# A change to a kernel

A Trainium2 kernel in Tile. Each change is traced through the code before it is run; then its result is given, and at the end why.

## The inputs

From the reference program:

~~~python
kernel_name = 'mk_gnn_preln_d2_gnn_r8_4cfd62'
~~~

The reference program's inputs, by name, type and shape:

~~~text
x: float32 [6250, 128]
src: int32 [200000]
dst: int32 [200000]
edge_attr_64: float32 [200000, 64]
edge_weight: float32 [200000]
L0_gnn_We1: float32 [64, 128]
L0_gnn_be1: float32 [128]
L0_gnn_We2: float32 [128, 128]
L0_gnn_be2: float32 [128]
L0_gnn_Wt: float32 [1, 128]
L0_gnn_bt: float32 [128]
L0_gnn_Wn1: float32 [256, 128]
L0_gnn_bn1: float32 [128]
L0_gnn_Wn2: float32 [128, 128]
L0_gnn_bn2: float32 [128]
L1_gnn_W1: float32 [128, 128]
L1_gnn_b1: float32 [128]
L1_gnn_W2: float32 [128, 128]
L1_gnn_b2: float32 [128]
~~~

## The kernel

This version passes the check below. Parts that the changes do not touch are left out, as marked.

~~~python
import math
from contextlib import ExitStack
import concourse.bass as bass
import concourse.tile as tile
from concourse import mybir
F32 = mybir.dt.float32
F16 = mybir.dt.float16
I32 = mybir.dt.int32
U8 = mybir.dt.uint8
AF = mybir.ActivationFunctionType
OP = mybir.AluOpType
AX = mybir.AxisListType
PSUM = bass.MemoryType.PSUM
DRAM = bass.MemoryType.DRAM
P = 128
GT = 4
# ... lines 17 to 28 left out
EARLY = 300
# ... lines 30 to 35 left out
class Piece:
    def __init__(self, lo, hi, groups, wmax):
        self.lo, self.hi, self.groups, self.wmax = lo, hi, groups, wmax
        self.next_lo = None
class Plan:
    def __init__(self, n_nodes, n_edges):
# ... lines 42 to 45 left out
        self.NG = len(self.groups)
        self.wmax = max(w for _, _, w in self.groups)
        limit = int(KEEP * ET)
        early = min(EARLY, limit // 3)
        blocks, cur, used, t = [], [], 0, 0
        while True:
            n = 1
            while n < 8 and r(t, n + 1) <= CAP:
                n += 1
            w = r(t, n)
            if used + w > SE:
                left, o = SE - used, 0
                for i, (t0, n0, w0) in enumerate(cur):
                    w1 = w0 + left // len(cur) + (1 if len(cur) - i <= left % len(cur) else 0)
                    cur[i] = (t0, n0, w1, o)
                    o += w1
                blocks.append(cur)
                cur, used = [], 0
                if t >= early:
                    break
            cur.append((t, n, w))
# ... lines 67 to 69 left out
        self.ND = sum(len(b) for b in blocks)
        while t < limit:
            b0, cur = t, []
            while True:
                n = 1
                while n < 8 and r(t, n + 1) <= CAP:
                    n += 1
                w = r(t, n)
                if cur and self.span(b0, t - b0) + 1 + w > SW:
                    break
                cur.append((t, n, w, None))
                t += n
            blocks.append(cur)
        self.TA = t
        self.blocks = blocks
        self.agroups = [(t, n, w) for b in blocks for t, n, w, _ in b]
        self.NA = len(self.agroups)
        self.awmax = max(w for _, _, w in self.agroups)
# ... lines 88 to 90 left out
        self.p0 = self.pieces(self.groups, [int(c * self.NG) for c in CUTS])
        self.p0[-1].next_lo = top
        self.pb = self.pieces(self.bgroups, [int(c * self.NBG) for c in CUTS_B])
        self.pb[-1].next_lo = top
# ... lines 95 to 100 left out
        self.pb[0].hi = max(self.pb[0].hi, self.CA)
        assert self.CA <= self.pb[0].next_lo and self.NE > 0 and self.NE < len(blocks)
        self.runs = (self.width_runs(self.groups, LC), self.width_runs(self.agroups + self.bgroups, LC))
        self.o_a = self.NG
# ... lines 105 to 127 left out
    def pieces(self, groups, cuts):
        cuts = sorted({0, len(groups)} | {c for c in cuts if 0 < c < len(groups)})
        out = []
        for c0, c1 in zip(cuts[:-1], cuts[1:]):
# ... lines 132 to 134 left out
            w = max(w for _, _, w in groups[c0:c1])
            hi = int(m) + d + w
            if out and lo <= out[-1].lo:
                q = out[-1]
                q.groups, q.hi, q.wmax = (q.groups[0], c1), max(hi, q.hi), max(w, q.wmax)
                continue
            out.append(Piece(lo, hi, (c0, c1), w))
        for p, q in zip(out[:-1], out[1:]):
            p.next_lo = q.lo
            q.hi = max(q.hi, p.hi)
        return out
    def tables(self):
# ... lines 147 to 150 left out
        lim = np.array([[w - 1 for _, _, w in self.runs[0] + self.runs[1]]], np.float32)
        regs = np.zeros((4, self.NRP), np.float32)
        regs[2], regs[3] = -self.n_nodes, self.n_nodes
        for o, ps in ((0, self.p0), (self.o_b, self.pb)):
            for p in ps:
                i, j = p.groups
                regs[0, o + i:o + j] = p.lo
                regs[1, o + i:o + j] = p.hi - p.wmax - p.lo
# ... lines 159 to 170 left out
    def bases(self, dst):
        import numpy as np
        first = dst[::P]
        rows = np.zeros((3, self.ET), np.int32)
# ... lines 175 to 181 left out
        for o, gs in ((0, self.groups), (self.o_a, self.agroups), (self.o_b, self.bgroups)):
            for i, (t, _, _) in enumerate(gs):
# ... lines 184 to 196 left out
def build(tc, a, out, n_nodes, n_edges):
    nc = tc.nc
    pl = Plan(n_nodes, n_edges)
    NT = (n_nodes + P - 1) // P
    NTF = n_nodes // P
    NREM = n_nodes - NTF * P
    ET, NG, NA, NBG, TA = pl.ET, pl.NG, pl.NA, pl.NBG, pl.TA
# ... lines 204 to 211 left out
    NBL = len(pl.blocks)
    HB = (NT + 1) // 2
    ONE = 512 // NT
    with ExitStack() as ctx:
        consts = ctx.enter_context(tc.tile_pool(name="consts", bufs=1))
        dram = ctx.enter_context(tc.tile_pool(name="dram", bufs=1, space=DRAM))
        gtab = dram.tile([n_nodes, 3 * 64], F32, name="gtab")
        htab = dram.tile([n_nodes, 2 * P], F16, name="htab")
        x1d = dram.tile([n_nodes, P], F32, name="x1d")
        wide = [SE if i < pl.NE else SW for i in range(NBL)]
        cnt = [dram.tile([P, NT * wide[i]], F16 if i < pl.NE else U8, name=f"cnt{i}") for i in range(NBL)]
        part = [dram.tile([P, SW], F32, name=f"part{i}") for i in range(NBL)]
        XB = [0] * NBL
# ... lines 225 to 243 left out
        NI = max(512, NT * AW)
# ... lines 245 to 256 left out
        mx = consts.tile([P, sum(NRUN)], F32, name="mx")
        mn = consts.tile([P, 2 * NLC + 2], F32, name="mn")
        keep = consts.tile([P, 1], F32, name="keep")
        most = consts.tile([1, NT], F32, name="most")
# ... lines 261 to 263 left out
        def lead(bp):
            cuts = [0] + list(range(NG, NR, 400)) + [NR]
            wid = max(b - a for a, b in zip(cuts[:-1], cuts[1:]))
            for c0, c1 in zip(cuts[:-1], cuts[1:]):
# ... lines 268 to 273 left out
                if c0 == 0:
                    kb = keys(bp, 0)
                    next(kb)
# ... lines 277 to 311 left out
        def keys(bp, c):
# ... lines 313 to 337 left out
            while u < t0 + m:
                w = width[u]
                e = u
                while e < t0 + m and width[e] == w:
# ... lines 342 to 359 left out
        def fits(bp, t0, t1):
            r = 0
            for i, d in enumerate((dl, dl2)):
                for u, n, _ in pl.runs[i]:
# ... lines 364 to 376 left out
        def verdict(bp, bps):
            lim = bp.tile([P, sum(NRUN)], F32, name="lim")
            nc.sync.dma_start(lim, row_ap(a["lim_rows"], 0, P, sum(NRUN)))
# ... lines 380 to 400 left out
        def stats(pool, x4, k, mv, rows=P):
            st = pool.tile([P, 4, 6], F32, name="stat")
            for j in range(k):
                nc.vector.bn_stats(st[:rows, j], x4[:rows, j])
                nc.vector.bn_aggr(mv[:rows, j], st[:rows, j])
        def normal(h4, x4, k, rs, nm, o, rows=P):
            for j in range(k):
                nc.scalar.activation(h4[:rows, j], x4[:rows, j], AF.Relu,
                                     bias=nm[:rows, o + j:o + j + 1], scale=rs[:rows, o + j:o + j + 1])
        def node_chunks(a0, a1):
            res, s = [], a0
            while s < a1:
                if s == NTF:
                    res.append((s, 1, NREM))
                    s += 1
                else:
                    k = min(4, min(a1, NTF) - s)
                    res.append((s, k, P))
                    s += k
            return res
        def rows_of(ap, s, k, rows):
            if rows == P:
                return ap[s * P:(s + k) * P, :].rearrange("(j p) c -> p j c", p=P)
            return ap[s * P:s * P + rows, :].rearrange("(j p) c -> p j c", j=1)
        def nodes_in(wp, pp, hv):
            chunks = node_chunks(0, NT)
            nch = len(chunks)
            batches, c = [], 0
            for n in (1,) + (2,) * nch:
                if c < nch:
                    batches.append(chunks[c:c + n])
# ... lines 432 to 434 left out
            def fetch(b):
                for s, k, rows in b:
                    x4 = wp.tile([P, 4, P], F32, name="x4", bufs=nch)
                    nc.sync.dma_start(x4[:rows, :k], rows_of(a["x"], s, k, rows))
                    xs[s] = x4
            def roots(b, mv):
                k, rows = 4 * (len(b) - 1) + b[-1][1], b[0][2]
                v, w, y, u, nm = (wp.tile([P, 8], F32, name=f"nt{i}")[:rows, :k] for i in range(5))
                for i, (s, _, _) in enumerate(b):
                    rsnm[s] = (y, nm, 4 * i)
                if batches.index(b) % 2 == 0 or b is batches[1]:
# ... lines 446 to 452 left out
                for _ in range(3):
# ... lines 454 to 459 left out
            def moments(b, mv):
# ... lines 461 to 463 left out
                todo = [(4 * i + j, xs[s][:rows, j], rows) for i, (s, k, rows) in enumerate(b) for j in range(k)]
                for i in range(len(todo) + 2):
                    if i < len(todo):
                        o, x, rows = todo[i]
                        yield nc.vector.bn_stats(st[:rows, o], x)
                    if i >= 2:
                        o, x, rows = todo[i - 2]
                        yield nc.vector.bn_aggr(mv[:rows, o], st[:rows, o])
            def norms():
                prev = iter(())
                for b in batches + [None]:
                    if b is not None:
# ... lines 476 to 480 left out
                    while live:
                        for it in list(live):
                            if next(it, it) is it:
                                live.remove(it)
                    yield 1
                    if b is not None:
                        prev = roots(b, mv)
            def apply(s, k, rows):
                rs, nm, o = rsnm[s]
                x4 = xs[s]
                for j in range(k):
                    h, r, m = hv[:rows, s + j], rs[:rows, o + j:o + j + 1], nm[:rows, o + j:o + j + 1]
                    if j == 3 and s > 4 and s % 8 == 0:
                        nc.vector.tensor_scalar(h, x4[:rows, j], r, m, op0=OP.mult, op1=OP.add)
                        nc.vector.tensor_scalar(h, h, 0.0, None, op0=OP.max)
                    else:
                        nc.scalar.activation(h, x4[:rows, j], AF.Relu, bias=m, scale=r)
# ... lines 498 to 508 left out
            def store(s, k, rows):
# ... lines 510 to 512 left out
                nc.sync.dma_start(rows_of(gtab, s, k, rows), g4[:rows, :k])
# ... lines 514 to 520 left out
            next(nit)
            next(nit)
            for c in range(nch + 3):
                if c < nch:
                    apply(*chunks[c])
                if c % 2 == 0:
                    next(nit, None)
                if 0 <= c - 1 < nch:
                    turn(*chunks[c - 1])
                    copy(*chunks[c - 1])
                if 0 <= c - 2 < nch:
                    prod(*chunks[c - 2])
                    store(*chunks[c - 2])
                yield 1
        def gather(dst, tab, idx):
            nc.gpsimd.indirect_dma_start(
                out=dst, out_offset=None, in_=tab,
                in_offset=bass.IndirectOffsetOnAxis(ap=idx, axis=0))
        def onehot(dst, w, cols, at=0):
            k = cols.shape[1]
            nc.vector.tensor_tensor(out=dst, in0=iotah[:, None, at:at + w].to_broadcast([P, k, w]),
                                    in1=cols[:, :, None].to_broadcast([P, k, w]), op=OP.is_equal)
        def newton(v, y, u, nm, mv):
            yield nc.vector.tensor_scalar(v, mv[..., 1], EPS, None, op0=OP.add)
            yield nc.vector.tensor_scalar(y.bitcast(I32), v.bitcast(I32), -0.5, float(0x5F3759DF),
                                          op0=OP.mult, op1=OP.add)
            for _ in range(3):
                yield nc.vector.scalar_tensor_tensor(u, y, -0.5, y, op0=OP.mult, op1=OP.mult)
# ... lines 549 to 554 stand in the diff
        def mid_chunk(wp, pp, get, s, k, rows, h2, tag, q, x4=None):
            hl = h2[:, s:s + k]
            if x4 is None:
                x4 = wp.tile([P, 4, P], F32, name="xm")
                nc.sync.dma_start(x4[:rows, :k], rows_of(a["x"], s, k, rows))
                yield "d"
                yield "d"
                yield "v"
                add_h(x4, s, k, rows, h2)
            st = wp.tile([P, 4, 6], F32, name="stm")
            mv = wp.tile([P, 4, 2], F32, name="mvm")
            for j0 in range(0, k, 2):
                j1 = min(j0 + 2, k)
                yield "p"
                pn = pp.tile([P, 2, P], F32, name="pn", tag=tag)
                for j in range(j0, j1):
                    c = (s + j) * P
# ... lines 572 to 578 stand in the diff
            for j in range(k):
                yield "v"
                nc.vector.bn_aggr(mv[:rows, j], st[:rows, j])
            y, nm = (wp.tile([P, 4], F32, name=f"nm{i}") for i in range(2))
            v, u = (wp.tile([P, 4], F32, name=f"nv{i}") for i in range(2))
            yield "v"
            for _ in newton(*(t[:rows, :k] for t in (v, y, u, nm)), mv[:rows, :k]):
                yield "v"
            h4 = wp.tile([P, 4, P], F32, name="h4b")
            for j in range(k):
                yield "a"
                nc.scalar.activation(h4[:rows, j], x4[:rows, j], AF.Relu,
                                     bias=nm[:rows, j:j + 1], scale=y[:rows, j:j + 1])
            yield "v"
# ... lines 593 to 600 stand in the diff
                nc.vector.tensor_reduce(most[:, s:s + 1], get(1, c, e - c)[0:1], AX.X, OP.max)
        def out_chunk(wp, pp, cols, s, k, rows, h2, xt=None):
            n = (k - 1) * P + rows
            if xt is None:
                x4 = wp.tile([P, 4, P], F32, name="xo")
                nc.sync.dma_start(x4[:rows, :k], rows_of(x1d, s, k, rows))
            else:
                x4 = xt[1][:, s - xt[0]:s - xt[0] + k]
            pt = pp.tile([P, 4, P], F32, name="pt3", tag="o1")
            for j in range(k):
                for i in range(2):
                    nc.tensor.matmul(pt[:, j, :rows], h2[:rows, s + j, i], identh[:rows, :rows],
                                     start=(i == 0), stop=(i == 1))
            yield k * 0.107
# ... lines 615 to 631 left out
            nc.vector.scalar_tensor_tensor(y2[:rows, :k], y[:rows, :k], 0.0, x4[:rows, :k],
                                           op0=OP.max, op1=OP.add)
            nc.sync.dma_start(rows_of(out, s, k, rows), y2[:rows, :k])
        def regs(engine, i, k, top):
            _, vals = nc.values_load_multi_w_load_instructions(
# ... lines 637 to 640 left out
        def edges_main(h2, late):
            with ExitStack() as c2:
# ... lines 643 to 646 left out
                mp = c2.enter_context(tc.tile_pool(name="emid", bufs=2))
                pA = c2.enter_context(tc.tile_pool(name="epA", bufs=1, space=PSUM))
                pK = c2.enter_context(tc.tile_pool(name="epK", bufs=1, space=PSUM))
                c2.enter_context(tc.manual_schedule())
                ld, st, todo = {}, {}, []
                asz = max(p.hi - p.lo for p in pl.p0)
                cur = {}
                clear = []
                def ready_piece(i):
                    p = pl.p0[i]
                    k = pl.p0[i - 1].hi - p.lo if i else 0
                    t = ap.tile([P, 2, asz], F32, name="acc")
                    cur["next"] = t
                    for part in range(2):
                        for c in range(k, p.hi - p.lo, 256):
                            e = min(c + 256, p.hi - p.lo)
                            clear.append(lambda part=part, c=c, e=e: nc.vector.memset(t[:, part, c:e], 0.0))
                def open_piece(i):
                    while clear:
                        clear.pop(0)()
                    p, t = pl.p0[i], cur["next"]
                    if i:
                        q, old = pl.p0[i - 1], cur["acc"]
                        k = q.hi - p.lo
                        nc.vector.tensor_copy(t[:, :, 0:k], old[:, :, p.lo - q.lo:p.lo - q.lo + k])
                    cur.update(i=i, acc=t)
# ... lines 673 to 679 stand in the diff
                    e = lp.tile([64, LD * GT * P], F32, name="ea")
                    nc.sync.dma_start(e[:, 0:c1 - c0], a["eaT"][:, c0:c1])
                    tb = lp.tile([P, LD * GT * P], F32, name="tb")
                    nc.sync.dma_start(tb[:, 0:c1 - c0], row_ap(a["ew"], c0, P, c1 - c0))
                    ld[L] = (e, tb)
                def fetch(g):
                    t0, k, w = groups[g]
                    G4 = gp.tile([P, GT, 192], F32, name="G4")
                    for t in range(t0, t0 + k):
                        gather(G4[:, t - t0], gtab, srcT[:, t:t + 1])
                    st[g] = dict(G4=G4, n=k * P, k=k, w=w, t0=t0)
                def gate(g):
                    d = st[g]
# ... lines 693 to 697 left out
                def first(g):
# ... lines 699 to 702 left out
                    d["p1"] = pA.tile([P, GT * P], F32, name="p1", tag="p1")
# ... lines 704 to 709 left out
                def second(g):
                    d = st[g]
                    n = d["n"]
                    p = pA.tile([P, GT * P], F32, name="pb2")
# ... lines 714 to 726 left out
                LAST = int(UNTIL * NG)
                G3 = min(t for t, _, w in pl.agroups[pl.ND:] + [(TA, 0, NT)] if w > ONE) // GT
                def ring():
                    turn["at"] = (turn["at"] + 1) % (3 if FIRST * NG - 4 < cur["g"] < G3 else 4)
# ... lines 731 to 734 left out
                def blk_of(b):
# ... lines 736 to 738 left out
                    return r.rearrange("p (x w) -> p x w", x=NT)
                def one_hots(g):
                    t0, k, _ = groups[g]
# ... lines 742 to 744 left out
                    for t in range(t0, t0 + k):
                        w = tile_of[t][4]
                        n = NT * w
# ... lines 748 to 751 left out
                    if tile_of[t0 + k - 1][1] >= pl.ND - 1:
                        C = wp.tile([P, GT, NT], F16, name="C", bufs=3)
                        onehot(C[:, :k], NT, key2[:, t0:t0 + k], 1)
# ... lines 755 to 757 left out
                def count(g, j):
                    if not 0 <= g < NG or j >= groups[g][1] or groups[g][0] + j >= TA:
# ... lines 760 to 767 left out
                    xm = NT if w <= ONE else HB
                    parts = [(0, xm)] + ([(xm, NT)] if xm < NT else [])
                    if t == t0:
                        kst["ps"] = [ring() for _ in parts]
                    ps = kst["ps"]
                    last = t == t0 + n - 1
                    for c, (x0, x1) in enumerate(parts):
                        nc.tensor.matmul(ps[c][:, :(x1 - x0) * w], obs[t], R[:, x0 * w:x1 * w],
                                         start=(t == t0), stop=(last and not (dense and t == t0)))
                        if dense and t == t0:
                            nc.tensor.matmul(
                                ps[c][:, :(x1 - x0) * w].rearrange("p (x w) -> p x w", w=w)[:, :, 0],
                                obs[t - 1], hot[t - 1][1][:, x0:x1], start=False, stop=last)
# ... lines 781 to 795 left out
                    for (x0, x1), q in zip(parts, ps):
                        nc.scalar.activation(
                            blk[:, x0:x1, at], q[:, :(x1 - x0) * w].rearrange("p (x w) -> p x w", w=w), AF.Copy)
                    if kst["i"] == len(pl.blocks[b]):
                        for c in range(8):
                            stores.append((b, blk, NT * c // 8, NT * (c + 1) // 8))
                stores = []
                def store():
                    if stores:
                        b, blk, x0, x1 = stores.pop(0)
                        nc.sync.dma_start(cnt[b][:, x0 * wide[b]:x1 * wide[b]],
                                          blk[:, x0:x1].rearrange("p x w -> p (x w)"))
                def ready():
                    return min([c[2] for c in active] + [c[1] for c in todo] + [pl.p0[cur["i"]].lo // P])
                def early():
                    for b in range(pl.NE, NBL):
                        while b >= kst["b"] or any(x[0] == b for x in stores):
                            yield 0
                        xe = min(ready(), (LAST - cur["g"] - 4) // EVERY)
                        if xe < 4:
                            return
                        p = banks[3][:, 0:SW]
                        prev = None
                        for x in range(xe + 1):
                            if x < xe:
                                if x % 4 == 0:
                                    n = min(4, xe - x)
                                    u = wp.tile([P, 4, SW], U8, name="eu")
                                    nc.sync.dma_start(u[:, 0:n].rearrange("p x w -> p (x w)"),
                                                      cnt[b][:, x * SW:(x + n) * SW])
                                    if x == 0:
                                        yield 1
                                f = wp.tile([P, SW], F16, name="ef16")
                                if x % 2:
                                    nc.vector.tensor_copy(f, u[:, x % 4])
                                else:
                                    nc.scalar.activation(f, u[:, x % 4], AF.Copy)
                            if prev is not None:
                                for i in range(2):
                                    nc.tensor.matmul(p, h2[:, x - 1, i], prev, start=(x == 1 and i == 0),
                                                     stop=(x == xe and i == 1))
                            prev = f
                            yield 1
                        t = wp.tile([P, SW], F32, name="part")
                        nc.scalar.activation(t, p, AF.Copy)
                        nc.sync.dma_start(part[b], t)
                        XB[b] = xe
                def again():
                    n = MORE * SW
                    slots = []
                    for r in raws[1:]:
                        for o in range(0, NT * SW - 3 * n + 1, 3 * n):
# ... lines 848 to 850 left out
                    def ahead():
                        for b in range(pl.NE, NBL):
                            if XB[b]:
                                continue
                            if cur["last"]:
                                return
                            x1 = min(ready(), NTF)
                            for x in range(0, x1, MORE):
                                yield b, x, min(x + MORE, x1), x1
                    src = ahead()
                    LA, LW = len(slots) - 2, 2
                    k, p = 0, None
                    while True:
                        while len(plan) < k + LA:
                            c = next(src, None)
                            if c is None:
                                break
                            plan.append(c)
                            b, x0, x1, _ = c
                            t, _ = slots[(len(plan) - 1) % len(slots)]
                            nc.sync.dma_start(t[:, 0:x1 - x0].rearrange("p x w -> p (x w)"),
                                              cnt[b][:, x0 * SW:x1 * SW])
                            if len(plan) > LA:
                                break
                        for i in ([k + LW] if k else range(LW + 1)):
                            if i < len(plan):
                                b, x0, x1, _ = plan[i]
                                t, f = slots[i % len(slots)]
                                m = 2 if cur["end"] else 1
                                if m:
                                    nc.vector.tensor_copy(f[:, 0], t[:, 0])
                                if x1 - x0 > m:
                                    nc.scalar.activation(f[:, m:x1 - x0], t[:, m:x1 - x0], AF.Copy)
                        if k == len(plan):
                            return
                        b, x0, x1, xe = plan[k]
                        if x0 == 0:
                            p = banks[b % 2][:, 0:SW]
                        f = slots[k % len(slots)][1]
                        for x in range(x0, x1):
                            for i in range(2):
                                nc.tensor.matmul(p, h2[:, x, i], f[:, x - x0], start=(x == 0 and i == 0),
                                                 stop=(x + 1 == xe and i == 1))
                        XB[b] = x1
                        k += 1
                        if x1 == xe:
                            t = wp.tile([P, SW], F32, name="part")
                            nc.scalar.activation(t, p, AF.Copy)
                            nc.sync.dma_start(part[b], t)
                        yield x1 == xe
                def mix(g, j0):
                    if not 0 <= g < NG:
                        return
                    d = st[g]
                    if j0 == 0:
                        d["pz"] = pA.tile([P, GT, P], F32, name="pz")
# ... lines 907 to 914 left out
                def act(g):
                    d = st[g]
                    k = d["k"]
                    d["hi"] = wp.tile([P, GT, P], F16, name="hi")
                    nc.scalar.activation(d["hi"][:, :k], d["z"][:, :k], AF.Relu)
                def low(g):
                    d = st[g]
                    k = d["k"]
                    d["lo"] = wp.tile([P, GT, P], F16, name="lo")
                    nc.vector.scalar_tensor_tensor(d["lo"][:, :k], d["z"][:, :k], 0.0, d["hi"][:, :k],
# ... lines 925 to 930 left out
                def seg(g):
                    d = st[g]
                    k, w = d["k"], d["w"]
                    p = pA.tile([P, 2, WMAX], F32, name="ps", tag="ps")
                    for j in range(k):
                        nc.tensor.matmul(p[:, 0, :w], d["hi"][:, j], d["S"][:, j, :w],
                                         start=(j == 0), stop=False)
                        nc.tensor.matmul(p[:, 0, :w], d["lo"][:, j], d["S"][:, j, :w],
                                         start=False, stop=(j == k - 1))
# ... lines 940 to 942 left out
                    d["ps"] = p
                def put(g):
                    d = st.pop(g)
                    w, p = d["w"], d["ps"]
                    pc = pl.p0[cur["i"]]
                    i = g - pc.groups[0]
                    if i % 4 == 0:
                        cur["regs"] = regs(DVE, g, min(4, pc.groups[1] - g), pc.hi - pc.lo - pc.wmax)
                    v, acc = cur["regs"][i % 4], cur["acc"]
                    nc.vector.tensor_add(acc[:, :, bass.ds(v, w)], acc[:, :, bass.ds(v, w)],
                                         p[:, :, :w])
                    if g + 4 == pc.groups[1] and g + 4 < NG:
                        ready_piece(cur["i"] + 1)
                    if g + 1 == pc.groups[1]:
                        close_piece()
                        if g + 1 < NG:
                            open_piece(cur["i"] + 1)
                def run(f, g):
# ... lines 961 to 979 stand in the diff
                            c[3] -= c[1] == "p"
                            c[1] = next(c[0], None)
                            if c[1] is None:
# ... lines 983 to 989 stand in the diff
                load(0)
                for g in range(NG + 5):
                    cur.update(end=g >= NG, last=g >= NG + 2, g=g)
                    most = 1 if groups[min(g, NG - 1)][0] < TA else 2
                    if g % LD == 0 and (g // LD + 1) * LD < NG:
                        load(g // LD + 1)
                    run(fetch, g)
                    tick("d", most)
                    run(act, g - 3)
                    run(first, g)
                    count(g - 3, 0)
                    run(one_hots, g - 2)
                    tick("v", most)
# ... lines 1003 to 1005 left out
                    run(relu1, g)
                    run(sel, g - 3)
                    tick("v", most)
                    run(low, g - 3)
                    tick("v", most)
                    run(put, g - 4)
                    tick("v", most)
                    run(second, g - 1)
                    tick("v", most)
                    tick("p", most)
                    tick("a", most)
                    count(g - 3, 2)
                    if FIRST * NG < g < G3 and g % EVERY == 0:
# ... lines 1019 to 1025 stand in the diff
                    tick("v", most)
                    run(pre, g - 2)
                    tick("v", most)
                    run(seg, g - 3)
                    if g == NG - 12:
                        for i in range(FIRSTS):
                            nc.sync.dma_start(places[i], cnt[0][:, i * STEP * SE:(i + 1) * STEP * SE].bitcast(U8))
# ... lines 1033 to 1042 stand in the diff
                    store()
                for _ in late:
                    pass
                n = 0
                while todo or active or clear:
                    if not active:
                        tick("dvap", 4)
                    for _ in range(len(active)):
                        c = active[0]
# ... lines 1052 to 1061 stand in the diff
                LA, LW = len(places), 4
                fp = c2.enter_context(tc.tile_pool(name="afull", bufs=LW + 2))
                gp = c2.enter_context(tc.tile_pool(name="agath", bufs=GB))
                wp = c2.enter_context(tc.tile_pool(name="awork", bufs=2))
                cp = c2.enter_context(tc.tile_pool(name="aacc", bufs=1))
                pK = c2.enter_context(tc.tile_pool(name="apK", bufs=2, space=PSUM))
                pD = c2.enter_context(tc.tile_pool(name="apD", bufs=2, space=PSUM))
                pO = c2.enter_context(tc.tile_pool(name="apO", bufs=3, space=PSUM))
                c2.enter_context(tc.manual_schedule())
                todo, active = [], []
                acca = cp.tile([P, pl.CA + SW], F32, name="acca")
                accb = [cp.tile([P, p.hi - p.lo], F32, name=f"accb{i}") for i, p in enumerate(pl.pb)]
                zeros = cp.tile([P, SW], F32, name="zeros")
                s = pl.pb[0].lo // P
                xt = (s, cp.tile([P, NT - s, P], F32, name="xt"))
                cur = {"b": 0}
                done = set()
                def keep_rows():
                    s = xt[0]
                    nc.sync.dma_start(xt[1][:, 0:NTF - s], rows_of(x1d, s, NTF - s, P))
                    if NREM:
                        nc.sync.dma_start(xt[1][:NREM, NTF - s:], rows_of(x1d, NTF, 1, NREM))
                def emit(p, t, lo, hi):
                    for s, k, rows in node_chunks(lo // P, hi // P):
                        n = (k - 1) * P + rows
                        todo.append((t[:, s * P - p:s * P - p + n], s, k, rows))
                def join():
# ... lines 1089 to 1094 left out
                    emit(p.lo, accb[0], p.lo, p.next_lo)
                def finish_b():
                    i = cur["b"]
                    p = pl.pb[i]
                    if i + 1 < len(pl.pb):
                        q = pl.pb[i + 1]
                        k = p.hi - q.lo
                        nc.vector.tensor_add(accb[i + 1][:, 0:k], accb[i + 1][:, 0:k],
                                             accb[i][:, q.lo - p.lo:q.lo - p.lo + k])
                    cur["b"] += 1
                    if i == 0:
                        done.add("b")
                        join()
                    else:
                        emit(p.lo, accb[i], p.lo, p.next_lo)
                steps = [(b, x0, min(x0 + STEP, NT)) for b in range(NBL) for x0 in range(XB[b], NT, STEP)]
                counts, bytes8, parts = {}, {}, {}
                def load(i):
                    if i >= len(steps):
                        return
                    b, x0, x1 = steps[i]
                    w = wide[b]
                    t = places[i % LA]
                    if b < pl.NE:
                        t = t.bitcast(F16)
                    (counts if b < pl.NE else bytes8)[i] = t.rearrange("p (x w) -> p x w", w=w)
                    if i >= FIRSTS:
                        nc.sync.dma_start(t[:, 0:(x1 - x0) * w], cnt[b][:, x0 * w:x1 * w])
                    if x0 and x0 == XB[b]:
                        parts[b] = cp.tile([P, SW], F32, name="cp", bufs=3)
                        nc.sync.dma_start(parts[b], part[b])
                def widen(i):
                    if i not in bytes8:
                        return
                    t, n = bytes8.pop(i), steps[i][2] - steps[i][1]
                    f = counts[i] = fp.tile([P, STEP, SW], F16, name="cf")
                    m = (4 * n + 3) // 7
                    nc.vector.tensor_copy(f[:, 0:m], t[:, 0:m])
                    if m < n:
                        nc.scalar.activation(f[:, m:n], t[:, m:n], AF.Copy)
                gb = {}
                def pool_load(g):
                    t0, k, w = pl.bgroups[g]
                    H4 = gp.tile([P, GT, 2, P], F16, name="H4")
                    for j in range(k):
                        gather(H4[:, j].rearrange("p a c -> p (a c)"), htab, srcT[:, t0 + j:t0 + j + 1])
# ... lines 1141 to 1152 left out
                def pool_put(g):
                    w, p = pl.bgroups[g][2], gb.pop(g)
                    pc, t = pl.pb[cur["b"]], accb[cur["b"]]
                    i = g - pc.groups[0]
                    if i % 4 == 0:
                        cur["regs"] = regs(DVE, pl.o_b + g, min(4, pc.groups[1] - g), pc.hi - pc.lo - pc.wmax)
                    v = cur["regs"][i % 4]
# ... lines 1160 to 1162 left out
                def block_put(b, p):
                    if b < pl.NE:
                        g0 = pl.o_a + sum(len(x) for x in pl.blocks[:b])
# ... lines 1166 to 1171 left out
                    else:
                        lo, hi = pl.blo[b], pl.bhi[b]
                        (v,) = regs(DVE, pl.o_k + b, 1, hi - lo)
                        to = acca[:, lo:hi + SW][:, bass.ds(v, SW)]
                        if XB[b]:
# ... lines 1177 to 1179 left out
                        if b + 1 == NBL:
# ... lines 1181 to 1183 left out
                    if b + 1 < NBL:
                        nxt = pl.blo[b + 1] if b + 1 >= pl.NE else 0
                        emit(0, acca, cur.get("end", 0), nxt)
                        cur["end"] = max(cur.get("end", 0), nxt)
                    else:
                        emit(0, acca, cur.get("end", 0), pl.pb[0].lo)
                        done.add("a")
                        join()
                def side(most=1):
                    while len(active) < most and todo:
                        c = todo.pop(0)
                        active.append(out_chunk(wp, pO, *c, h2, xt if c[1] >= xt[0] else None))
                    spent = 0.0
                    for it in list(active):
                        t = next(it, None)
                        if t is None:
                            active.remove(it)
                        spent += t or 0.0
                    return spent
                TG, LAG = 4.0, 9.0
                now, pg, mm, pt = 0.0, 0, 0, 0
                for i in range(LA):
                    load(i)
                sp = verdict(cp, pO)
                while pg < min(NBG, GB):
                    pool_load(pg)
                    pg += 1
                for i in range(LW):
                    widen(i)
                prev, p = None, None
                for i, (b, x0, x1) in enumerate(steps):
                    if x0 == XB[b]:
                        prev, p = p, pK.tile([P, 512], F32, name="pc")
                    t = counts.pop(i)
                    w = wide[b]
                    for x in range(x0, x1):
                        rows = P if x < NTF else NREM
                        for j in range(2):
                            nc.tensor.matmul(p[:, 0:w], h2[:rows, x, j], t[:rows, x - x0, :],
                                             start=(x == XB[b] and j == 0), stop=(x == NT - 1 and j == 1))
                    now += 2 * (x1 - x0) * w / 2400.0
                    while pt < mm:
                        pool_put(pt)
                        pt += 1
                        if pg < NBG:
                            pool_load(pg)
                            pg += 1
                    if mm < NBG and TG * (mm + 1) + LAG < now:
                        pool_mm(mm)
# ... lines 1233 to 1239 left out
                    if x0 == XB[b] and prev is not None:
                        block_put(b - 1, prev[:, 0:SW])
                    else:
                        now += side()
                        next(sp, None)
# ... lines 1245 to 1247 left out
                while pt < NBG or todo or active or prev is not None:
                    late = now > TG * NBG + LAG
                    while pt < mm:
# ... lines 1251 to 1255 left out
                    if mm < NBG and (late or TG * (mm + 1) + LAG < now or not (todo or active)):
# ... lines 1257 to 1259 left out
                    if prev is not None:
                        block_put(NBL - 1, prev[:, 0:SW])
# ... lines 1262 to 1264 left out
                for _ in sp:
                    pass
        def spread(acc, wp, pp, t, hi, lo, deg):
# ... lines 1268 to 1274 left out
            for c in range(NC):
# ... lines 1276 to 1278 left out
                nc.tensor.matmul(p, hi, s, start=True, stop=False)
# ... lines 1280 to 1287 left out
        def edges_general(acc):
            with tc.tile_pool(name="fw", bufs=1) as wp, \
                    tc.tile_pool(name="fpp", bufs=1, space=PSUM) as pp:
                nc.vector.memset(acc, 0.0)
                with tc.For_i(0, ET, 1) as t:
# ... lines 1293 to 1316 left out
                    hi = wp.tile([P, P], F16, name="fhi")
                    nc.scalar.activation(hi, z, AF.Relu)
                    lo = wp.tile([P, P], F16, name="flo")
                    nc.vector.scalar_tensor_tensor(lo, z, 0.0, hi, op0=OP.max, op1=OP.subtract)
                    spread(acc, wp, pp, t, hi, lo, True)
        def agg_general(acc):
            with tc.tile_pool(name="gw", bufs=1) as wp, \
                    tc.tile_pool(name="gpp", bufs=1, space=PSUM) as pp:
                nc.vector.memset(acc[:, 0], 0.0)
                with tc.For_i(0, ET, 1) as t:
# ... lines 1327 to 1329 left out
                    gather(H.rearrange("p a c -> p (a c)"), htab, ix)
                    spread(acc, wp, pp, t, H[:, 0], H[:, 1], False)
        hp = ctx.enter_context(tc.tile_pool(name="h2p", bufs=1))
        assert 2 * SE == SW
        raws = [hp.tile([P, NT * SW], U8, name=f"blk{i}") for i in range(2)]
        places = [r[:, o:o + STEP * SW] for r in raws for o in range(0, NT * SW - STEP * SW + 1, STEP * SW)]
        FIRSTS = min(len(places) // 2, NT // STEP)
        h2 = hp.tile([P, NT, 2, P], F16, name="h2")
        hv = h2.rearrange("p t a c -> p t (a c)").bitcast(F32)
# ... lines 1339 to 1344 left out
        with ExitStack() as c2:
            wp = c2.enter_context(tc.tile_pool(name="n1", bufs=2))
            pp = c2.enter_context(tc.tile_pool(name="n1p", bufs=3, space=PSUM))
# ... lines 1348 to 1359 left out
            next(n1)
# ... lines 1361 to 1366 left out
            next(n1)
# ... lines 1368 to 1372 left out
            got = next(late)
            for _ in n1:
                pass
            while got != 2:
                got = next(late)
        edges_main(h2, late)
        lc.close()
        agg_main(h2)
        flag = nc.values_load(flagi[0:1, 0:1], min_val=0, max_val=1)
        with tc.If(flag != 0):
            with tc.tile_pool(name="facc", bufs=1) as fa:
                acc = fa.tile([P, 2, NC * 512], F32, name="facc")
                h2 = fa.tile([P, NT, 2, P], F16, name="fh2")
                for s, k, rows in node_chunks(0, NT):
                    with tc.tile_pool(name="n0", bufs=1) as wp:
                        x4 = wp.tile([P, 4, P], F32, name="x0")
                        nc.sync.dma_start(x4[:rows, :k], rows_of(a["x"], s, k, rows))
                        mv = wp.tile([P, 4, 2], F32, name="mv0")
                        stats(wp, x4, k, mv, rows)
                        v, rs, u, nm = (wp.tile([P, 4], F32, name=f"n0{i}") for i in range(4))
                        for _ in newton(*(t[:rows, :k] for t in (v, rs, u, nm)), mv[:rows, :k]):
                            pass
                        normal(h2[:, s:s + k].rearrange("p j a c -> p j (a c)").bitcast(F32),
                               x4, k, rs, nm, 0, rows)
                edges_general(acc)
                with tc.tile_pool(name="n2", bufs=2) as wp, \
                        tc.tile_pool(name="n2p", bufs=2, space=PSUM) as pp:
                    for c in node_chunks(0, NT):
                        for _ in mid_chunk(wp, pp, lambda r, c, n: acc[:, r, c:c + n], *c, h2, "pn", nc.sync):
                            pass
                agg_general(acc)
                with tc.tile_pool(name="n3", bufs=2) as wp, \
                        tc.tile_pool(name="n3p", bufs=2, space=PSUM) as pp:
                    for s, k, rows in node_chunks(0, NT):
                        n = (k - 1) * P + rows
                        for _ in out_chunk(wp, pp, acc[:, 0, s * P:s * P + n], s, k, rows, h2):
                            pass
# ... lines 1410 to 1435 left out
    rows = [np.asarray(ins[n]) for n in ("We2", "Wn1", "Wn2", "W1", "W2")]
    rows[1] = rows[1][P:]
# ... lines 1438 to 1451 left out
~~~

## The check

Each version is built for the chip and then run in the instruction-level simulator with its race detector on. The run must end, and the outputs must be finite and agree with the reference within bounds. A version can fail by a data race, a semaphore race, a deadlock, NaN or inf, wrong values, a read of memory that it has not written, or a refusal by the build. The simulator fills memory that was never written with NaN and refuses most reads of bytes that still belong to an earlier tile. Tile gives a tile its slot at its first write; tiles of one tag take their slots in the order in which the code first writes them, while other ready work may be reordered; a deadlock over slots is found when the kernel is built.

## Change 1, to the kernel above

~~~diff
--- before.py
+++ after.py
@@ -549,6 +549,12 @@
                 yield nc.vector.tensor_mul(u, u, v)
                 yield nc.vector.scalar_tensor_tensor(y, u, 1.5, y, op0=OP.add, op1=OP.mult)
             yield nc.vector.scalar_tensor_tensor(nm, mv[..., 0], -1.0, y, op0=OP.mult, op1=OP.mult)
+        def put_rows(q, tab, s, k, rows, t):
+            m = min(k, NTF - s) if rows == P else k
+            if m:
+                q.dma_start(rows_of(tab, s, m, rows), t[:rows, :m])
+            if m < k:
+                q.dma_start(rows_of(tab, NTF, 1, NREM), t[:NREM, m:k])
         def add_h(x4, s, k, rows, h2):
             h = h2[:, s:s + k].rearrange("p j a c -> p j (a c)").bitcast(F32)
             nc.vector.tensor_add(x4[:rows, :k], x4[:rows, :k], h[:rows])
@@ -572,7 +578,7 @@
                     nc.tensor.matmul(pn[:rows, j - j0], get(0, c, rows), wn2, start=True, stop=False)
                     nc.tensor.matmul(pn[:rows, j - j0], get(1, c, rows)[0:1], bn2r, start=False, stop=True)
                 nc.vector.tensor_add(x4[:rows, j0:j1], pn[:rows, :j1 - j0], x4[:rows, j0:j1])
-            q.dma_start(rows_of(x1d, s, k, rows), x4[:rows, :k])
+            put_rows(q, x1d, s, k, rows, x4)
             for j in range(k):
                 yield "v"
                 nc.vector.bn_stats(st[:rows, j], x4[:rows, j])
@@ -593,8 +599,7 @@
             nc.vector.tensor_copy(hl[:rows, :, 0], h4[:rows, :k])
             yield "v"
             nc.vector.tensor_sub(hl[:rows, :, 1], h4[:rows, :k], hl[:rows, :, 0])
-            q.dma_start(rows_of(htab, s, k, rows),
-                        hl[:rows].rearrange("p j a c -> p j (a c)"))
+            put_rows(q, htab, s, k, rows, hl.rearrange("p j a c -> p j (a c)"))
             c, e = max(s * P, pl.blo[pl.NE]), (s + k - 1) * P + rows
             if c < e:
                 yield "v"
@@ -673,7 +678,8 @@
                 def close_piece():
                     p, t = pl.p0[cur["i"]], cur["acc"]
                     get = lambda r, c, n: t[:, r, c - p.lo:c - p.lo + n]
-                    for s, k, rows in node_chunks(p.lo // P, p.next_lo // P):
+                    chunks = last_chunks() if p is pl.p0[-1] else node_chunks(p.lo // P, p.next_lo // P)
+                    for s, k, rows in chunks:
                         todo.append((get, s, k, rows))
                 def load(L):
                     c0, c1 = L * LD * GT * P, min((L + 1) * LD * GT * P, EPAD)
@@ -961,19 +967,30 @@
                     if 0 <= g < NG:
                         f(g)
                 active, held = [], {}
+                def last_chunks():
+                    p = pl.p0[-1]
+                    c = node_chunks(p.lo // P, p.next_lo // P)
+                    if len(c) > 1 and c[-1][2] < P and c[-2][1] < 4 and p.hi >= NT * P:
+                        s, k, _ = c[-2]
+                        c[-2:] = [(s, k + 1, P)]
+                    return c
                 def hold():
-                    p = pl.p0[-1]
-                    for s, k, rows in node_chunks(p.lo // P, p.next_lo // P)[-2:]:
-                        t = mp.tile([P, k, P], F32, name=f"xl{s}", bufs=1)
-                        nc.sync.dma_start(t[:rows], rows_of(a["x"], s, k, rows))
-                        held[s] = (t, s, k, rows)
+                    s, k, rows = last_chunks()[-1]
+                    t = mp.tile([P, k, P], F32, name="xl", bufs=1)
+                    m = k if rows < P else min(k, NTF - s)
+                    if m:
+                        nc.sync.dma_start(t[:rows, :m], rows_of(a["x"], s, m, rows))
+                    if m < k:
+                        nc.vector.memset(t[:, m:k], 0.0)
+                        nc.sync.dma_start(t[:NREM, m:k], rows_of(a["x"], NTF, 1, NREM))
+                    held[s] = (t, s, m, rows), (t[:, m:k], s + m, k - m, NREM)
                 def tick(kinds, most=1):
                     if clear and "v" in kinds:
                         clear.pop(0)()
                         return True
                     while len(active) < most and todo:
                         c = todo.pop(0)
-                        it = mid_chunk(mp, pA, *c, h2, "ps", nc.sync, held.get(c[1], (None,))[0])
+                        it = mid_chunk(mp, pA, *c, h2, "ps", nc.sync, held[c[1]][0][0] if c[1] in held else None)
                         active.append([it, next(it), c[1], (c[2] + 1) // 2])
                     for c in active:
                         if c[1] in kinds:
@@ -983,7 +1000,7 @@
                                 active.remove(c)
                             return True
                     return False
-                more, whole, soon = None, True, early()
+                more, soon = None, early()
                 cur.update(g=0, last=False)
                 ready_piece(0)
                 open_piece(0)
@@ -1019,7 +1036,7 @@
                         next(soon, 0)
                     if (g - 4) * GT > TA and not stores and g < NG - STOP:
                         more = more or again()
-                        whole = next(more, True)
+                        next(more, None)
                     mix(g - 2, 0)
                     mix(g - 2, 2)
                     count(g - 3, 3)
@@ -1033,10 +1050,11 @@
                     if g == NG - 6:
                         hold()
                     if g == NG - 2:
-                        for c in held.values():
-                            add_h(*c, h2)
-                    if g >= NG and not whole:
-                        whole = next(more, True)
+                        for c in sum(held.values(), ()):
+                            if c[2]:
+                                add_h(*c, h2)
+                    if g >= NG and more:
+                        next(more, None)
                     next(late, None)
                     store()
                 while stores:
@@ -1052,10 +1070,10 @@
                         if tick("dvap", 4) and c in active:
                             active.append(active.pop(0))
                     n += 1
-                    if n % 3 == 0 and not whole and not todo and all(c[3] <= 0 for c in active):
-                        whole = next(more, True)
-                while not whole:
-                    whole = next(more, True)
+                    if n % 3 == 0 and more and not todo:
+                        next(more, None)
+                for _ in more or ():
+                    pass
         def agg_main(h2):
             with ExitStack() as c2:
                 GB = 9
~~~

### Trace

1. The diff, hunk by hunk.
 - `put_rows`: new helper. It splits a store into `m` full tiles plus one tile of `NREM` rows.
 - `mid_chunk`: the `x1d` and `htab` stores go through it.
 - `close_piece`: the last piece uses `last_chunks()`.
 - `last_chunks`, `hold`, `tick`: a short last chunk merges into its predecessor as `(s, k + 1, P)`. One tile `xl` replaces two tiles `xl{s}`, and `held` maps to a pair of tuples.
 - `whole` is dropped. `again()` is now advanced each turn from `g >= NG`, every third tail pass, and finally to exhaustion.
 - `add_h` is called per part, skipping parts with a count of zero.

2. Merge arithmetic. Take NTF = 78, NREM = 16 and last chunks (76, 2, 128), (78, 1, 16) as an example. The merged chunk is (76, 3, 128). In `hold`, `m = min(3, 2) = 2`; the DMA fills `t[:, :2]`, the memset zeroes `t[:, 2:3]`, and a second DMA fills 16 rows of it. Memset and DMA overlap in one tile, so Tile orders them. All 128 rows are then written before any read.

3. Does `add_h` read unwritten rows of `h2`? The parts are `(t, 76, 2, 128)` and `(t[:, 2:3], 78, 1, 16)`. The second touches only `h[:16]`. `sum(held.values(), ())` concatenates a pair of tuples, so `c[2]` is 2 and then 1. Closed.

4. `mid_chunk` with rows = 128 on tile 78: `get(0, c, rows)` reads accumulator columns up to NT * P. The merge requires `p.hi >= NT * P`, and `ready_piece` clears from the overlap up to `p.hi - p.lo`. Columns are in range and written. Surplus rows hold a zero input plus products of cleared or accumulated columns; `EPS` keeps the root finite. They land in `h2` rows past NREM, which `agg_main` avoids with `rows = P if x < NTF else NREM`.

5. Stores: `put_rows` gives m = 2, then `rows_of(tab, NTF, 1, NREM)` with `t[:NREM, 2:3]`. Shapes are [128, 2, c] and [16, 1, c]; both match and no row passes `n_nodes`. For an ordinary chunk m equals k, and a short one also takes m = k. Closed.

6. The reduce into `most` now spans up to NT * P. Those columns exist. The lines that initialise and consume `most` are left out; a larger maximum could at worst raise the flag and take the general path. When no merge happens, `t[:, m:k]` is an empty slice that is never used as an operand; whether slicing itself objects cannot be told here. SBUF use of `xl` is equal or smaller.

7. Now `again()`. Before, `if g >= NG and not whole` and `while not whole` stopped at the end of the block in hand. Blocks planned past it kept `XB[b] == 0` and were recomputed in `agg_main`, so chunks prefetched and widened for them were never used. After the change, `for _ in more or (): pass` consumes every planned chunk and sets `XB[b] = x1`, so their products reach `part[b]`.

8. Is every consumed chunk fully widened? The lines are `m = 2 if cur["end"] else 1`, `nc.vector.tensor_copy(f[:, 0], t[:, 0])` and `nc.scalar.activation(f[:, m:x1 - x0], t[:, m:x1 - x0], AF.Copy)`. With m = 1, VectorE writes column 0 and ScalarE columns 1 onward, so all are covered. With `cur["end"]` true (`end=g >= NG`), m is 2: column 0 and columns 2 onward are written. Column 1 is not written by any printed line.

9. Who reads column 1? `nc.tensor.matmul(p, h2[:, x, i], f[:, x - x0], ...)` for every x in the chunk, so x = x0 + 1 reads `f[:, 1]`. The slot is a view of `raws[1]` that an earlier chunk or a count block has written. The bytes are finite old data, so neither the unwritten-memory check nor tile ownership need object, and the order is clean. The product uses another chunk's counts for that node tile.

10. Does the old code reach this? Widening runs `LW = 2` chunks ahead: turn k widens k + 2. Old turns from NG on happen only while a block is open. If at most two chunks of it remained after the `g < NG - STOP` cutoff, only chunks of the next, discarded block were widened with m = 2. That agrees with a passing run. If MORE is 1, column 1 never exists and the gap is harmless; the value of MORE is left out. The guard `x1 - x0 > m` and the 0:m-like split suggest chunks of several tiles.

11. New trips. At g = NG, `more` is a generator object and truthy, so each of the five turns g = NG .. NG + 4 advances it; `cur["last"]` stops new blocks only from NG + 2, and a block already started in `ahead()` runs to its end. All chunks widened in those turns and in the tail use m = 2, and all are now consumed. With MORE of 2 or more, every full one of them contributes a stale tile. The totals then go to `part[b]`, and `agg_main` starts at `XB[b]`, so nothing recomputes them.

12. Other places. Dropping `all(c[3] <= 0 ...)` only lets these matmuls precede the pending `pn` matmuls; they use `banks[b % 2]` against tag "ps", different PSUM tiles, and Tile orders bank reuse with the `part` copy. `x1 = min(ready(), NTF)` is taken from finished chunks, so `h2` is ready. `parts` has `bufs=3` while `load` runs LA steps ahead. Another block with a large `XB[b]` has few remaining steps, so a fourth part could be requested before `block_put` releases the first. The sync queue would then hold later loads. STEP and the block count are left out, so this stays only possible.

13. Weighing: the merge is sound on the printed lines. The fault met on every schedule, if chunks hold two or more tiles, is the uncovered column 1 now feeding kept sums. It gives finite wrong values with no ordering error. The slot deadlock in `parts` ranks below it. A pass would need MORE equal to 1 or no chunks left at NG; the riskiest new access is then the consumption of `f` after NG. The forecast is wrong values, with moderate confidence.

Verdict before the run: it gives wrong values (chance of passing: 42 in 100).

### Result

The version deadlocked.

~~~text
DeadlockException: Deadlock detected!
Tile cp_33728 (needed by I-33729, InstDMACopy from kernel.py::1143) is waiting for a slot of tag 'cp' (without tag= or offset=, a tile's tag is its name) of pool 'aacc' (bufs=3); all of that tag's slots are held by cp_33290, cp_33543, cp_33661.
Tile H4_34067 (needed by I-34070, InstDMACopy from kernel.py::536) is waiting for a slot of tag 'H4' (without tag= or offset=, a tile's tag is its name) of pool 'agath' (bufs=9); all of that tag's slots are held by H4_33491, H4_33564, H4_33633, H4_33680, H4_33745, H4_33816, H4_33888, H4_33933, H4_33983.
If the tiles on a line above must be live at the same time, raise bufs= for their tag or give some of them another tag.
  line 1448, in kernel: with tile.TileContext(nc) as tc:
~~~

## Trying a fix

Step 12 found it: `cp_33728` needs a fourth `cp` slot while three unreleased `parts` hold `bufs=3`; the `H4` wait likely follows. Loading each part at its block's start needs no extra space. Steps 8 to 11's uncovered column 1 is mended too.

~~~diff
--- before.py
+++ after.py
@@ -883,7 +883,7 @@
                                 b, x0, x1, _ = plan[i]
                                 t, f = slots[i % len(slots)]
-                                m = 2 if cur["end"] else 1
+                                m = min(2 if cur["end"] else 1, x1 - x0)
                                 if m:
-                                    nc.vector.tensor_copy(f[:, 0], t[:, 0])
+                                    nc.vector.tensor_copy(f[:, 0:m], t[:, 0:m])
                                 if x1 - x0 > m:
                                     nc.scalar.activation(f[:, m:x1 - x0], t[:, m:x1 - x0], AF.Copy)
@@ -1139,7 +1139,4 @@
                     if i >= FIRSTS:
                         nc.sync.dma_start(t[:, 0:(x1 - x0) * w], cnt[b][:, x0 * w:x1 * w])
-                    if x0 and x0 == XB[b]:
-                        parts[b] = cp.tile([P, SW], F32, name="cp", bufs=3)
-                        nc.sync.dma_start(parts[b], part[b])
                 def widen(i):
                     if i not in bytes8:
@@ -1233,4 +1230,7 @@
                     if x0 == XB[b]:
                         prev, p = p, pK.tile([P, 512], F32, name="pc")
+                        if x0:
+                            parts[b] = cp.tile([P, SW], F32, name="cp", bufs=3)
+                            nc.sync.dma_start(parts[b], part[b])
                     t = counts.pop(i)
                     w = wide[b]
~~~

A part is now requested when its block starts, and `block_put(b - 1)` follows that block's first step, so at most two parts are live and three slots suffice. Columns 0 to m are written for every chunk length. Space is unchanged. The remaining risks are a left-out line that reads `parts` earlier, and a fault in the merged last chunk that the build stop hid. A pass is likely. Chance of passing: 80 in 100.

The patched version passed the check.

The pass confirms that the `cp` cycle is gone; the patched version was not run on a chip. It cures the fault with the three slots kept and all planned chunks still consumed. Given up is the early request of a part, which was issued along with the lookahead of `load`. The column 1 hunk follows from the printed lines, but no run tested it alone, so it is not proven.

## Why change 1 failed

The deciding rule is a count of live tiles: a part is held from its request until its block's `block_put`, which comes only after the next block has begun. With requests made LA steps ahead, that count depends on how short the blocks are. The read of `parts` in `block_put` and the later calls of `load` stand in left-out lines, so both are inferred from the printed names and `LA`. A fourth request by itself only waits. It becomes a deadlock when work that must come before the first `block_put` needs something queued behind the waiting DMA on the sync queue, such as the loads of `out_chunk`. Which instruction closes the cycle here, the message does not name. Before the change, draining after NG stopped at the end of a block, so fewer blocks had a nonzero `XB[b]` and fewer parts were requested at all.

On a chip. The build stops while the instructions are being ordered, so no program exists and nothing reaches a chip.

The trace in hindsight. Step 12 reached the place and closed it as "only possible", because STEP and the block count are left out. The ratio needs neither NT nor STEP: `places` takes NT // STEP pieces from each of two `raws`, so `LA` is 2 * (NT // STEP), about two whole blocks' worth of steps. Of four partly finished blocks in a row, the fourth part is requested while the first is still held once the remaining steps of the second and third fit, to within a step or so, in that window, because the first is held until the second block has begun. Whether there are such blocks still rests on the block count and on `ready()`, whose values are not printed.

Step 13 ranked wrong values as "met on every schedule", above the slot cycle. A slot deadlock is found while the kernel is built, before any value exists, so it comes first if both hold. Its condition for a pass, "MORE equal to 1 or no chunks left at NG", is incomplete for the same reason: with MORE equal to 1 the slots can still deadlock.

Steps 8 to 11 on the uncovered column 1 follow from the code if MORE is at least 2, but no run shows wrong values. The patched version does not have the gap: VectorE copies columns below `m`, with `m` capped at the chunk length, and ScalarE the rest. Step 10's account of why the older kernel tolerated it is a guess.

To carry over. When a change shortens blocks, or makes more of them request a tile, recount how many per-block tiles a fixed lookahead in steps can keep live against `bufs`, since shorter blocks put more of them in the same window. Weigh a possible slot deadlock ahead of wrong values, because the build meets it first.
